# A change to a kernel

A Trainium2 kernel in raw Bass. Each change is traced through the code before it is run; then its result is given, and at the end why.

## The inputs

From the reference program:

~~~python
kernel_name = 'mk_conv_preact_d2_conv_nchw256_r4_2b1e96'
~~~

The reference program's inputs, by name, type and shape:

~~~text
x: float32 [32, 64, 56, 56]
L0_conv_dw_weight: float32 [64, 1, 3, 3]
L0_conv_prelu1_a: float32 [64]
L0_conv_bn1_gamma: float32 [64]
L0_conv_bn1_beta: float32 [64]
L0_conv_bn1_mean: float32 [64]
L0_conv_bn1_var: float32 [64]
L0_conv_pw_weight: float32 [64, 64]
L0_conv_prelu2_a: float32 [64]
L0_conv_bn2_gamma: float32 [64]
L0_conv_bn2_beta: float32 [64]
L0_conv_bn2_mean: float32 [64]
L0_conv_bn2_var: float32 [64]
L1_conv_W: float32 [576, 64]
L1_conv_b: float32 [576]
~~~

## The kernel

This version passes the check below.

~~~python
from contextlib import ExitStack
import concourse.bass as bass
from concourse import mybir
F32 = mybir.dt.float32
BF16 = mybir.dt.bfloat16
FP16 = mybir.dt.float16
U32 = mybir.dt.uint32
ALU = mybir.AluOpType
ACT = mybir.ActivationFunctionType
AX = mybir.AxisListType
P = 128
RING = 4
EPS = 1e-5
def preact_involution_kernel(nc, x, dw, a1, gam1, bet1, mu1, var1, pw, a2, gam2, bet2, mu2, var2, W, b, out):
    B, C, H, WD = x.shape
    KK = 9
    NPIX = H * WD
    TILES = B * C // P
    ROWS = 7
    CH = ROWS * WD
    CHUNKS = H // ROWS
    QUARTERS = CHUNKS // 2
    QP = 2 * CH
    QR = 2 * ROWS
    HP, WP = H + 2, WD + 2
    UNITS = QUARTERS * KK
    SLOTS = 3
    ADDS = 4
    N_GROUP = 2 * NPIX
    assert P == 2 * C and TILES % RING == 0 and UNITS % SLOTS == 0 and CH <= 512
    x_t = x.rearrange("(n s) c h w -> n (s c) (h w)", s=2)
    out_t = out.rearrange("(n s) c h w -> n (s c) (h w)", s=2)
    with ExitStack() as ctx:
        def sb(name, shape, dt):
            return ctx.enter_context(nc.sbuf_tensor(name, shape, dt))
        def sem(name):
            return ctx.enter_context(nc.semaphore(name))
        xb = sb("xb", [P, RING, NPIX], F32)
        signs = sb("signs", [P, HP, WP], BF16)
        q = sb("q", [P, 2, HP, WP], F32)
        mirror = sb("mirror", [P, 2, QUARTERS, ROWS, WP], F32)
        unused = sb("unused", [P, NPIX], BF16)
        ab = sb("ab", [P, 2, 2, CH], BF16)
        prod = sb("prod", [P, 2, KK, QP], F32)
        ob = sb("ob", [P, 2, QP], F32)
        st = sb("st", [P, RING, 28], F32)
        ident = sb("ident", [P, P], FP16)
        ident_bf = sb("ident_bf", [P, P], BF16)
        pw_k = sb("pw_k", [P, P], BF16)
        dw_diag = sb("dw_diag", [P, KK, P], BF16)
        pw_block = sb("pw_block", [P, P], BF16)
        pw_a = sb("pw_a", [P, P], BF16)
        pw_b = sb("pw_b", [P, P], BF16)
        ident_sg = sb("ident_sg", [P, P], BF16)
        pw_a_sg = sb("pw_a_sg", [P, P], BF16)
        pw_b_sg = sb("pw_b_sg", [P, P], BF16)
        ident_f32 = sb("ident_f32", [P, P], F32)
        w_t = sb("w_t", [P, KK, C], F32)
        bias = sb("bias", [P, KK], F32)
        col = sb("col", [P, 30], F32)
        minus_half = sb("minus_half", [P, 2], F32)
        minus_k_terms = sb("minus_k_terms", [P, 1], BF16)
        dws = sb("dws", [P, KK], F32)
        RAW = KK * C + C + 2 * KK + 10
        raw = prod[:, 0, 0, 0:RAW]
        LARGE = KK * C + KK
        w_raw, b_raw = raw[:, 0:KK * C], raw[:, KK * C:LARGE]
        pw_raw, dw_raw = raw[:, LARGE:LARGE + C], raw[:, LARGE + C:LARGE + C + KK]
        prm = raw[:, RAW - 10:RAW]
        tap_ps = ctx.enter_context(nc.psum_tensor("tap_ps", [P, SLOTS, 2, 512], F32))
        dw_ps = ctx.enter_context(nc.psum_tensor("dw_ps", [P, 512], F32))
        pw_ps = ctx.enter_context(nc.psum_tensor("pw_ps", [P, 512], F32))
        A1, GAM1, BET1, MU1, VAR1, A2, GAM2, BET2, MU2, VAR2 = range(10)
        (RS1, RS2,
         S1, SA, T1, S2, T2,
         SG, NTAU, A_SC, B_SC, A_BI, B_BI,
         HALF_T0, NEG_HALF_T0, KEEP_A, KEEP_B, STEP_A, STEP_B, W_A, W_B,
         TMP, VE1, VE2,
         SGD, NEG_D, S2_SG, NEG_K, NEG_DK, Z_BI) = range(30)
        SUM0, SH0, NM0, SQ0, SHV0, VAR0, RP0, R0, ZS, ZB, INVZ, RATIO, NEG_ZS, HALF_B = range(14)
        SUM1, SH1, NM1, SQ1, SHV1, VARIANCE1, RP1, QS, QB, B4, INV1, QS_ZS, MEAN1, CEN1 = range(14, 28)
        sums = sb("sums", [P, 2, CHUNKS], F32)
        scaled = sb("scaled", [P, CHUNKS], F32)
        def c_(n):
            return col[:, n:n + 1]
        def two(n):
            return col[:, n:n + 2]
        def p_(n):
            return prm[:, n:n + 1]
        params_in, bn2_in, weights_in = sem("params_in"), sem("bn2_in"), sem("weights_in")
        w_in, w_both_in = sem("w_in"), sem("w_both_in")
        ident_ready, pads_ready, half_ready = sem("ident_ready"), sem("pads_ready"), sem("half_ready")
        pool_set, dve_set, act_set = sem("pool_set"), sem("dve_set"), sem("act_set")
        var_eps_ready, rs_ready, signs_ready = sem("var_eps_ready"), sem("rs_ready"), sem("signs_ready")
        bias_ready, w_turned, pw_turned, k_ready, pwk_ready = sem("bias_ready"), sem("w_turned"), sem("pw_turned"), sem("k_ready"), sem("pwk_ready")
        consts_ready, w_copied = sem("consts_ready"), sem("w_copied")
        x_loaded = [sem(f"x_loaded{i}") for i in range(RING)]
        sum0_done, nm0_done, sq0_done, var0_done, r0_done = sem("sum0_done"), sem("nm0_done"), sem("sq0_done"), sem("var0_done"), sem("r0_done")
        signs_done, inv_z_done, ratio_done = sem("signs_done"), sem("inv_z_done"), sem("ratio_done")
        sum1_done, nm1_done, sq1_done, var1_done, r1_done = sem("sum1_done"), sem("nm1_done"), sem("sq1_done"), sem("var1_done"), sem("r1_done")
        shuffled = [sem(f"shuffled_{name}") for name in ("mean0", "var0", "mean1", "var1")]
        pow0_done, pow1_done, r0_step, r1_step = sem("pow0_done"), sem("pow1_done"), sem("r0_step"), sem("r1_step")
        last_summed = sem("last_summed")
        q_done, inverse_done, b4_done = sem("q_done"), sem("inverse_done"), sem("b4_done")
        mirrored = [sem("mirrored0"), sem("mirrored1")]
        dw_ready, ab_done, pw_ready, relu_done, h_ready, x1_done = (
            sem("dw_ready"), sem("ab_done"), sem("pw_ready"), sem("relu_done"), sem("h_ready"), sem("x1_done"))
        taps_ready, prod_done, added = sem("taps_ready"), sem("prod_done"), sem("added")
        folded, mean_added = sem("folded"), sem("mean_added")
        stored = [sem("stored0"), sem("stored1")]
        def wait(eng, s, value):
            if value > 0:
                eng.wait_ge(s, value)
        class Tile:
            def __init__(self, n):
                self.n, self.slot, self.par = n, n % RING, n % 2
                self.first, self.last = n == 0, n == TILES - 1
            def count(self, per, plus=0):
                return self.n * per + plus
            def rounds(self, per=16):
                return (self.n // RING + 1) * per
        def program(step):
            for i in range(-3, TILES + 1):
                step(*(Tile(i + d) if 0 <= i + d < TILES else None for d in range(-1, 4)))
        def due(u, delay, first, every, count, now, later):
            for piece in range(count):
                at = first + every * piece + delay
                tile = now if at < UNITS else later
                if tile and at % UNITS == u:
                    yield tile, piece
        def chunks_due(u, delay, mid, front):
            return due(u, delay, FIRST_CHUNK, CHUNK_EVERY, CHUNKS, front, mid)
        def quarters_due(u, delay, done, taps):
            return due(u, delay, KK, KK, QUARTERS, taps, done)
        def rows3(ap):
            return ap.rearrange("p (a b) -> p a b", b=WD)
        block = ctx.enter_context(nc.Block())
        @block.sync
        def _(sp):
            for n, v in enumerate((a1, gam1, bet1, mu1, var1)):
                sp.dma_start(prm[0:C, n:n + 1], v.rearrange("(c a) -> c a", a=1)).then_inc(params_in, 16)
            sp.dma_start(pw_raw[0:C, :], pw).then_inc(params_in, 16)
            sp.dma_start(dw_raw[0:C, :], dw.rearrange("c a i j -> c (a i j)")).then_inc(params_in, 16)
            sp.dma_start(xb[:, 0, :], x_t[0]).then_inc(x_loaded[0], 16)
            sp.dma_start(w_raw[0:C, :].rearrange("c (k i) -> c k i", k=KK), W.rearrange("(c k) i -> c k i", k=KK)).then_inc(w_in, 16)
            sp.dma_start(b_raw[0:C, :], b.rearrange("(c k) -> c k", k=KK)).then_inc(w_in, 16)
            sp.wait_ge(params_in, 16 * 7)
            sp.wait_ge(bn2_in, 16 * 5)
            sp.dma_start(raw[C:P, LARGE:RAW], raw[0:C, LARGE:RAW]).then_inc(weights_in, 16)
            sp.wait_ge(w_in, 16 * 2)
            sp.dma_start(raw[C:P, 0:LARGE], raw[0:C, 0:LARGE]).then_inc(w_both_in, 16)
            def store(t, qq):
                if t.last and qq == QUARTERS - 1:
                    sp.wait_ge(last_summed, 4)
                else:
                    wait(sp, added, t.count(4 * ADDS, ADDS * (qq + 1)))
                sp.dma_start(out_t[t.n, :, qq * QP:(qq + 1) * QP],
                             ob[:, qq % 2, :]).then_inc(stored[qq % 2], 16)
            def mirror_half(t, half):
                wait(sp, q_done, t.count(2, half + 1))
                for side in range(2):
                    own, other = slice(side * C, side * C + C), slice(P - C - side * C, P - side * C)
                    for qq in range(half * 2, half * 2 + 2):
                        first = (2 * qq + side) * ROWS + 1
                        sp.dma_start(mirror[own, t.par, qq, :, :], q[other, t.par, first:first + ROWS, :]).then_inc(mirrored[half], 16)
            def step(done, taps, mid, front, load):
                if load and not load.first:
                    wait(sp, q_done, load.count(2, -6))
                    sp.dma_start(xb[:, load.slot, :],
                                 x_t[load.n]).then_inc(x_loaded[load.slot], 16)
                for u in range(UNITS):
                    for t, qq in quarters_due(u, OUT_DELAY + 1, done, taps):
                        store(t, qq)
                    for half in range(2):
                        if mid and u == Q_AT[half] + 1:
                            if half == 0:
                                wait(sp, taps_ready, mid.count(UNITS, -UNITS))
                            mirror_half(mid, half)
            program(step)
            for s in stored:
                sp.wait_ge(s, 16 * 2 * TILES)
        @block.gpsimd
        def _(pool):
            pool.memset(minus_half[:], -0.5).then_inc(pool_set, 1)
            pool.memset(ident[:], 0.0).then_inc(pool_set, 1)
            for n, v in enumerate((a2, gam2, bet2, mu2, var2)):
                pool.dma_start(prm[0:C, 5 + n:6 + n], v.rearrange("(c a) -> c a", a=1)).then_inc(bn2_in, 16)
            pool.memset(pw_block[:], 0.0).then_inc(half_ready, 1)
            pool.wait_ge(pool_set, 2)
            pool.affine_select(out=ident[:], in_=ident[:], compare_op=ALU.not_equal, fill=1.0, base=0,
                               pattern=[[-1, P]], channel_multiplier=1).then_inc(ident_ready, 1)
            pool.wait_ge(var_eps_ready, 1)
            pool.tensor_tensor(col[:, RS1:RS2 + 1], col[:, VE1:VE2 + 1], minus_half[:], ALU.pow).then_inc(rs_ready, 1)
            pool.wait_ge(consts_ready, 1)
            def s_(t, n):
                return st[:, t.slot, n:n + 1]
            def rstd(t, shuf, own, other, var, var_done, power, pow_done):
                wait(pool, shuf, t.count(1, 1))
                pool.tensor_scalar(s_(t, var), s_(t, own), s_(t, other), EPS * N_GROUP, ALU.add, ALU.add).then_inc(var_done, 1)
                wait(pool, var_done, t.count(1, 1))
                pool.tensor_tensor(s_(t, power), s_(t, var), minus_half[:, 0:1], ALU.pow).then_inc(pow_done, 1)
            def rstd0(t):
                rstd(t, shuffled[1], SQ0, SHV0, VAR0, var0_done, RP0, pow0_done)
            def rstd1(t):
                rstd(t, shuffled[3], SQ1, SHV1, VARIANCE1, var1_done, RP1, pow1_done)
            def add(dst, a, c):
                return pool.tensor_tensor(dst, a, c, ALU.add).then_inc(added, 1)
            def products(qq):
                return [prod[:, qq % 2, n, :] for n in range(KK)]
            def fold(t, qq):
                wait(pool, prod_done, t.count(UNITS, KK * qq + KK - 1))
                pool.dma_start(prod[:, qq % 2, 0:4, :], prod[:, qq % 2, 4:8, :], accum_op=ALU.add,
                               max_dma_last_dim=4 * QP).then_inc(folded, 16)
            def add23(t, qq):
                pr = products(qq)
                pool.wait_ge(folded, t.count(16 * 4, 16 * (qq + 1)))
                add(pr[2], pr[2], pr[3])
            def add01(t, qq):
                pr = products(qq)
                add(pr[0], pr[0], pr[1])
            def add02(t, qq):
                pr = products(qq)
                pool.wait_ge(added, t.count(4 * ADDS, ADDS * qq + 2))
                add(pr[0], pr[0], pr[2])
            def final(t, qq):
                pr = products(qq)
                wait(pool, mean_added, t.count(4, qq + 1))
                wait(pool, stored[qq % 2], t.count(16 * 2, 16 * (qq // 2)))
                wait(pool, added, t.count(4 * ADDS, ADDS * qq + 3))
                add(ob[:, qq % 2, :], pr[8], pr[0])
            def step(done, taps, mid, front, load):
                for u in range(UNITS):
                    for what, delay in ((fold, 0), (add23, ADD23_DELAY), (add01, ADD01_DELAY), (add02, ADD02_DELAY),
                                        (final, OUT_DELAY)):
                        for t, qq in quarters_due(u, delay, done, taps):
                            if not (t.last and qq == QUARTERS - 1):
                                what(t, qq)
                    if front and u == R0_AT:
                        rstd0(front)
                    if mid and u == R1_AT:
                        rstd1(mid)
            program(step)
        @block.tensor
        def _(pe):
            pe.wait_ge(ident_ready, 1)
            pe.wait_ge(signs_ready, 3)
            pe.matmul(dw_ps[:, 0:P], pw_block[:], ident_bf[:], start=True, stop=True)
            pe.matmul(dw_ps[:, P:2 * P], pw_block[:], ident_sg[:], start=True, stop=True).then_inc(pw_turned, 1)
            pe.wait_ge(pwk_ready, 1)
            pe.matmul(pw_ps[:, 0:1], pw_k[:], minus_k_terms[:], start=True, stop=True).then_inc(k_ready, 1)
            pe.wait_ge(consts_ready, 1)
            def turn_w():
                pe.wait_ge(bias_ready, 1)
                for k in range(KK):
                    for side in range(2):
                        own = slice(side * C, side * C + C)
                        last = pe.matmul(tap_ps[own, 0, k // 8, (k % 8) * C:(k % 8) * C + C], w_raw[own, k * C:k * C + C],
                                         ident_f32[own, own], start=True, stop=True)
                last.then_inc(w_turned, 1)
            def unit(t, u):
                qq, k = divmod(u, KK)
                wait(pe, prod_done, t.count(UNITS, u + 1 - SLOTS))
                for half in range(2):
                    if u == half * UNITS // 2:
                        pe.wait_ge(mirrored[half], t.count(64, 64))
                for out_side in range(2):
                    for side in range(2):
                        own, to = slice(side * C, side * C + C), slice(out_side * C, out_side * C + C)
                        first = (2 * qq + side) * ROWS + 1
                        moving = q[own, t.par, first:first + ROWS, 1:1 + WD] if side == out_side else mirror[own, t.par, qq, :, 1:1 + WD]
                        mm = pe.matmul(rows3(tap_ps[to, u % SLOTS, side, 0:CH]), w_t[own, k, :], moving, start=True, stop=True)
                mm.then_inc(taps_ready, 1)
            def depthwise(t, c, taps):
                if c == 0 and taps.start == 0:
                    pe.wait_ge(signs_done, t.count(1, 1))
                if taps.start == 0:
                    wait(pe, ab_done, t.count(CHUNKS, c))
                for k in taps:
                    dy, dx = divmod(k, 3)
                    for side in range(2):
                        own = slice(side * C, side * C + C)
                        mm = pe.matmul(rows3(dw_ps[own, 0:CH]), dw_diag[own, k, own],
                                       signs[own, c * ROWS + dy:c * ROWS + dy + ROWS, dx:dx + WD],
                                       start=(k == 0), stop=(k == KK - 1))
                if taps.stop == KK:
                    mm.then_inc(dw_ready, 1)
            def pointwise(t, c):
                pe.wait_ge(ab_done, t.count(CHUNKS, c + 1))
                wait(pe, x1_done, t.count(CHUNKS, c))
                for n, pw_n in enumerate((pw_a, pw_b)):
                    for side in range(2):
                        own = slice(side * C, side * C + C)
                        mm = pe.matmul(pw_ps[own, 0:CH], pw_n[own, own], ab[own, c % 2, n, :], start=(n == 0), stop=(n == 1))
                mm.then_inc(pw_ready, 1)
            def add_h(t, c):
                pe.wait_ge(relu_done, t.count(CHUNKS, c + 1))
                for n, pw_n in enumerate((pw_a_sg, pw_b_sg)):
                    for side in range(2):
                        own = slice(side * C, side * C + C)
                        mm = pe.matmul(pw_ps[own, 0:CH], pw_n[own, own], ab[own, c % 2, n, :], start=False, stop=(n == 1),
                                       skip_group_check=True)
                mm.then_inc(h_ready, 1)
            def step(done, taps, mid, front, load):
                for u in range(UNITS):
                    if mid and mid.first and u == TURN_AT:
                        turn_w()
                    if taps and taps.first and u == 0:
                        pe.wait_ge(w_copied, 1)
                    if taps:
                        unit(taps, u)
                    for t, c in chunks_due(u, 0, mid, front):
                        depthwise(t, c, range(0, 5))
                    for t, c in chunks_due(u, 1, mid, front):
                        depthwise(t, c, range(5, KK))
                    for t, c in chunks_due(u, PW_DELAY, mid, front):
                        pointwise(t, c)
                    for t, c in chunks_due(u, ADD_H_DELAY, mid, front):
                        add_h(t, c)
            program(step)
        @block.scalar
        def _(act):
            def acts(o, i, f, **kw):
                return nc.scalar.activation(o, i, f, **kw)
            act.wait_ge(weights_in, 16)
            act.wait_ge(half_ready, 1)
            acts(dws[:], dw_raw, ACT.Sign).then_inc(act_set, 1)
            acts(pw_block[0:C, 0:C], pw_raw[0:C, :], ACT.Sign)
            acts(pw_block[C:P, C:P], pw_raw[C:P, :], ACT.Sign).then_inc(signs_ready, 1)
            def s_(t, n):
                return st[:, t.slot, n:n + 1]
            def conv_act(t, c):
                act.wait_ge(dw_ready, t.count(CHUNKS, c + 1))
                wait(act, h_ready, t.count(CHUNKS, c - 1))
                acts(ab[:, c % 2, 0, :], dw_ps[:, 0:CH], ACT.Sign, scale=c_(A_SC), bias=c_(A_BI))
                acts(ab[:, c % 2, 1, :], dw_ps[:, 0:CH], ACT.Sign, scale=c_(B_SC), bias=c_(B_BI)).then_inc(ab_done, 1)
            def relu_act(t, c):
                act.wait_ge(pw_ready, t.count(CHUNKS, c + 1))
                acts(pw_ps[:, 0:CH], pw_ps[:, 0:CH], ACT.Relu, scale=c_(NEG_D), bias=c_(NEG_DK)).then_inc(relu_done, 1)
            def sum0(t):
                act.wait_ge(x_loaded[t.slot], t.rounds())
                wait(act, sq1_done, t.count(1, -1))
                acts(unused[:], xb[:, t.slot, :], ACT.Copy, scale=-1.0 / N_GROUP, accum_out=s_(t, SUM0)).then_inc(sum0_done, 1)
            def square0(t):
                act.wait_ge(shuffled[0], t.count(1, 1))
                acts(s_(t, NM0), s_(t, SUM0), ACT.Identity, bias=s_(t, SH0)).then_inc(nm0_done, 1)
                act.wait_ge(nm0_done, t.count(1, 1))
                acts(unused[:], xb[:, t.slot, :], ACT.Square, bias=s_(t, NM0), accum_out=s_(t, SQ0)).then_inc(sq0_done, 1)
            def sum1(t):
                act.wait_ge(x1_done, t.count(CHUNKS, CHUNKS))
                wait(act, sum1_done, t.count(1, 0))
                acts(scaled[:], sums[:, t.par, :], ACT.Identity, scale=s_(t, NEG_ZS), bias=s_(t, HALF_B),
                     accum_out=s_(t, SUM1)).then_inc(sum1_done, 1)
            def square1(t, front):
                act.wait_ge(shuffled[2], t.count(1, 1))
                acts(s_(t, NM1), s_(t, SUM1), ACT.Identity, bias=s_(t, SH1)).then_inc(nm1_done, 1)
                act.wait_ge(nm1_done, t.count(2, 1))
                acts(s_(t, CEN1), s_(t, ZB), ACT.Identity, bias=s_(t, NM1)).then_inc(nm1_done, 1)
                act.wait_ge(nm1_done, t.count(2, 2))
                if front:
                    act.wait_ge(sq0_done, front.count(1, 1))
                else:
                    wait(act, sq1_done, t.count(1, 0))
                acts(unused[:], xb[:, t.slot, :], ACT.Square, scale=s_(t, ZS), bias=s_(t, CEN1), accum_out=s_(t, SQ1)).then_inc(sq1_done, 1)
            def sign0(t):
                wait(act, dw_ready, t.count(CHUNKS))
                acts(signs[:, 1:1 + H, 1:1 + WD], rows3(xb[:, t.slot, :]), ACT.Sign, bias=s_(t, NM0)).then_inc(signs_done, 1)
            def scales0(t):
                act.wait_ge(pow0_done, t.count(1, 1))
                acts(s_(t, R0), s_(t, RP0), ACT.Copy, scale=float(N_GROUP) ** 0.5)
                acts(s_(t, ZS), s_(t, RP0), ACT.Copy, scale=float(N_GROUP) ** 0.5, bias=1.0).then_inc(r0_step, 1)
                act.wait_ge(r0_step, t.count(1, 1))
                acts(s_(t, ZB), s_(t, NM0), ACT.Identity, scale=s_(t, R0), bias=c_(Z_BI))
                acts(s_(t, NEG_ZS), s_(t, ZS), ACT.Copy, scale=-1.0 / N_GROUP).then_inc(r0_done, 1)
                act.wait_ge(r0_done, t.count(1, 1))
                acts(s_(t, HALF_B), s_(t, ZB), ACT.Copy, scale=-0.5 / CHUNKS)
            def q_pass(t):
                if t.first:
                    act.wait_ge(bias_ready, 1)
                act.wait_ge(pow1_done, t.count(1, 1))
                acts(s_(t, QS), s_(t, RP1), ACT.Copy, scale=float(N_GROUP) ** 0.5).then_inc(r1_step, 1)
                acts(s_(t, MEAN1), s_(t, NM1), ACT.Copy, scale=-1.0)
                act.wait_ge(r1_step, t.count(1, 1))
                acts(s_(t, QS_ZS), s_(t, QS), ACT.Copy, scale=s_(t, ZS))
                acts(s_(t, QB), s_(t, CEN1), ACT.Copy, scale=s_(t, QS)).then_inc(r1_done, 1)
                act.wait_ge(r1_done, t.count(1, 1))
                wait(act, prod_done, t.count(UNITS, -UNITS))
            def q_half(t, half):
                a, z = half * H // 2, (half + 1) * H // 2
                acts(q[:, t.par, 1 + a:1 + z, 1:1 + WD], rows3(xb[:, t.slot, :])[:, a:z, :], ACT.Identity,
                     scale=s_(t, QS_ZS), bias=s_(t, QB)).then_inc(q_done, 1)
            def centre_bias(t):
                act.wait_ge(inverse_done, t.count(1, 1))
                acts(s_(t, B4), s_(t, INV1), ACT.Identity, bias=bias[:, 4:5]).then_inc(b4_done, 1)
            def add_mean(t, qq):
                act.wait_ge(prod_done, t.count(UNITS, KK * qq + KK))
                acts(prod[:, qq % 2, 8, :], prod[:, qq % 2, 8, :], ACT.Identity, bias=s_(t, MEAN1)).then_inc(mean_added, 1)
            sum0(Tile(0))
            square0(Tile(0))
            act.wait_ge(pads_ready, 2)
            sign0(Tile(0))
            act.wait_ge(consts_ready, 1)
            def step(done, taps, mid, front, load):
                for u in range(UNITS):
                    for t, qq in quarters_due(u, MEAN_DELAY, done, taps):
                        add_mean(t, qq)
                    for t, c in chunks_due(u, AB_DELAY, mid, front):
                        conv_act(t, c)
                    for t, c in chunks_due(u, PW_DELAY, mid, front):
                        relu_act(t, c)
                    if front:
                        for at, what in ((SUM0_AT, sum0), (SQUARE0_AT, square0), (SIGN0_AT, sign0), (SCALES0_AT, scales0)):
                            if u == at and not (front.first and what is not scales0):
                                what(front)
                    if mid and u == SUM1_AT:
                        sum1(mid)
                    if mid and u == B4_AT + 1:
                        centre_bias(mid)
                    if mid and u == SQUARE1_AT:
                        square1(mid, front)
                    if mid and u == Q_AT[0]:
                        q_pass(mid)
                    for half in range(2):
                        if mid and u == Q_AT[half]:
                            q_half(mid, half)
            program(step)
        @block.vector
        def _(dve):
            v = nc.vector
            steps = [0]
            def then(ins):
                steps[0] += 1
                ins.then_inc(dve_set, 1)
                dve.wait_ge(dve_set, steps[0])
            def s_(t, n):
                return st[:, t.slot, n:n + 1]
            PAIR = [i ^ 1 for i in range(32)]
            def shuffle(t, ready, own, other, shuf):
                wait(dve, ready, t.count(1, 1))
                v.stream_shuffle(s_(t, other), s_(t, own), PAIR).then_inc(shuf, 1)
            def mean0(t):
                shuffle(t, sum0_done, SUM0, SH0, shuffled[0])
            def var0(t):
                shuffle(t, sq0_done, SQ0, SHV0, shuffled[1])
            def mean1(t):
                shuffle(t, sum1_done, SUM1, SH1, shuffled[2])
            def var1(t):
                shuffle(t, sq1_done, SQ1, SHV1, shuffled[3])
            v.memset(signs[:], 0.0).then_inc(pads_ready, 1)
            v.memset(q[:], 0.0).then_inc(pads_ready, 1)
            dve.wait_ge(weights_in, 16)
            v.tensor_scalar(c_(VE1), p_(VAR1), EPS, None, ALU.add)
            v.tensor_scalar(c_(VE2), p_(VAR2), EPS, None, ALU.add).then_inc(var_eps_ready, 1)
            dve.wait_ge(ident_ready, 1)
            then(v.tensor_scalar(c_(SGD), p_(A2), 1.0, -2.0, ALU.is_gt, ALU.mult))
            then(v.tensor_scalar(c_(SGD), c_(SGD), 1.0, None, ALU.add))
            v.tensor_scalar(ident_sg[:], ident[:], c_(SGD), None, ALU.mult).then_inc(signs_ready, 1)
            v.tensor_copy(ident_bf[:], ident[:]).then_inc(signs_ready, 1)
            dve.wait_ge(act_set, 1)
            for k in range(KK):
                v.tensor_scalar(dw_diag[:, k, :], ident[:], dws[:, k:k + 1], None, ALU.mult)
            dve.wait_ge(rs_ready, 1)
            for g, be, mu, rs, s, t in ((GAM1, BET1, MU1, RS1, S1, T1), (GAM2, BET2, MU2, RS2, S2, T2)):
                then(v.tensor_tensor(c_(s), p_(g), c_(rs), ALU.mult))
                then(v.tensor_tensor(c_(TMP), c_(s), p_(mu), ALU.mult))
                then(v.tensor_tensor(c_(t), p_(be), c_(TMP), ALU.subtract))
            then(v.tensor_tensor(c_(SA), c_(S1), p_(A1), ALU.mult))
            mean0(Tile(0))
            then(v.tensor_scalar(c_(SG), c_(S1), 0.0, 2.0, ALU.is_ge, ALU.mult))
            then(v.tensor_scalar(c_(SG), c_(SG), -1.0, None, ALU.add))
            then(v.tensor_scalar(c_(NTAU), c_(SA), 0.0, -2.0, ALU.is_ge, ALU.mult))
            then(v.tensor_scalar(c_(NTAU), c_(NTAU), 1.0, None, ALU.add))
            then(v.tensor_tensor(two(A_SC), two(S1), two(SG), ALU.mult))
            then(v.tensor_scalar(two(A_BI), two(SG), c_(T1), None, ALU.mult))
            then(v.tensor_scalar(c_(HALF_T0), c_(T1), 0.0, 0.5, ALU.is_equal, ALU.mult))
            v.tensor_scalar(c_(NEG_HALF_T0), c_(HALF_T0), -1.0, None, ALU.mult)
            v.tensor_scalar(two(KEEP_A), two(A_BI), 0.0, None, ALU.is_le)
            v.tensor_scalar(c_(TMP), c_(HALF_T0), -1.0, 1.0, ALU.mult, ALU.add)
            then(v.tensor_scalar(two(STEP_A), two(A_SC), 0.0, c_(HALF_T0), ALU.not_equal, ALU.mult))
            v.tensor_scalar(two(W_A), two(SG), c_(TMP), None, ALU.mult)
            v.scalar_tensor_tensor(c_(A_BI), c_(A_SC), c_(NEG_HALF_T0), c_(A_BI), ALU.mult, ALU.add)
            then(v.scalar_tensor_tensor(c_(B_BI), c_(B_SC), c_(HALF_T0), c_(B_BI), ALU.mult, ALU.add))
            v.tensor_tensor(two(A_SC), two(A_SC), two(KEEP_A), ALU.mult)
            v.tensor_tensor(two(STEP_A), two(STEP_A), two(SG), ALU.mult)
            then(v.tensor_scalar(c_(NEG_K), c_(T1), 0.0, None, ALU.is_gt))
            then(v.scalar_tensor_tensor(c_(NEG_K), c_(T1), 0.0, c_(NEG_K), ALU.is_lt, ALU.subtract))
            then(v.tensor_tensor(c_(NEG_K), c_(NEG_K), c_(STEP_A), ALU.add))
            then(v.tensor_tensor(minus_k_terms[:], c_(NEG_K), c_(STEP_B), ALU.add))
            then(v.tensor_scalar(c_(NEG_D), p_(A2), -1.0, None, ALU.add))
            then(v.tensor_tensor(c_(NEG_D), c_(NEG_D), c_(SGD), ALU.mult))
            v.tensor_tensor(c_(S2_SG), c_(S2), c_(SGD), ALU.mult)
            dve.wait_ge(pw_turned, 1)
            v.tensor_copy(pw_k[:], dw_ps[:, 0:P]).then_inc(pwk_ready, 1)
            v.tensor_scalar(pw_a[:], dw_ps[:, 0:P], c_(W_A), None, ALU.mult)
            v.tensor_scalar(pw_b[:], dw_ps[:, 0:P], c_(W_B), None, ALU.mult)
            v.tensor_scalar(pw_a_sg[:], dw_ps[:, P:2 * P], c_(W_A), None, ALU.mult)
            v.tensor_scalar(pw_b_sg[:], dw_ps[:, P:2 * P], c_(W_B), None, ALU.mult)
            dve.wait_ge(k_ready, 1)
            then(v.tensor_copy(c_(NEG_K), pw_ps[:, 0:1]))
            v.tensor_tensor(c_(NEG_DK), c_(NEG_D), c_(NEG_K), ALU.mult)
            then(v.tensor_tensor(c_(TMP), c_(NEG_K), c_(S2), ALU.mult))
            v.tensor_tensor(c_(Z_BI), c_(T2), c_(TMP), ALU.add).then_inc(consts_ready, 1)
            dve.wait_ge(consts_ready, 1)
            dve.wait_ge(pads_ready, 2)
            var0(Tile(0))
            dve.wait_ge(w_both_in, 16)
            v.tensor_copy(ident_f32[:], ident[:])
            v.tensor_copy(bias[:], b_raw).then_inc(bias_ready, 1)
            def copy_w():
                dve.wait_ge(w_turned, 1)
                v.tensor_copy(w_t[:, 0:8, :].rearrange("p k c -> p (k c)"), tap_ps[:, 0, 0, :])
                v.tensor_copy(w_t[:, 8, :], tap_ps[:, 0, 1, 0:C]).then_inc(w_copied, 1)
            def inv_z(t):
                dve.wait_ge(r0_step, t.count(1, 1))
                v.reciprocal(s_(t, INVZ), s_(t, ZS)).then_inc(inv_z_done, 1)
            def ratio(t):
                dve.wait_ge(inv_z_done, t.count(1, 1))
                v.tensor_tensor(s_(t, RATIO), s_(t, INVZ), c_(S2_SG), ALU.mult).then_inc(ratio_done, 1)
            def x1_sum(t, c):
                if c == 0:
                    dve.wait_ge(ratio_done, t.count(1, 1))
                dve.wait_ge(h_ready, t.count(CHUNKS, c + 1))
                xc = xb[:, t.slot, c * CH:(c + 1) * CH]
                v.scalar_tensor_tensor(xc, pw_ps[:, 0:CH], s_(t, RATIO), xc, ALU.mult, ALU.add,
                                       accum_out=sums[:, t.par, c:c + 1]).then_inc(x1_done, 1)
            def centre_bias(t):
                wait(dve, r1_step, t.count(1, 1))
                v.reciprocal(s_(t, INV1), s_(t, QS)).then_inc(inverse_done, 1)
            def product(t, u):
                qq, k = divmod(u, KK)
                n = PLACE[k]
                dy, dx = divmod(k, 3)
                if u == 0:
                    dve.wait_ge(q_done, t.count(2, 2))
                if u == 4:
                    dve.wait_ge(b4_done, t.count(1, 1))
                if k == 0:
                    wait(dve, folded, t.count(16 * 4, 16 * (qq - 1)))
                elif n in FREED:
                    wait(dve, added, t.count(4 * ADDS, ADDS * (qq - 2) + FREED[n]))
                dve.wait_ge(taps_ready, t.count(UNITS, u + 1))
                r = qq * QR + dy
                v.scalar_tensor_tensor(
                    prod[:, qq % 2, n, :].rearrange("p (j a b) -> p j a b", j=2, b=WD),
                    tap_ps[:, u % SLOTS, :, 0:CH].rearrange("p j (a b) -> p j a b", b=WD),
                    s_(t, B4) if k == 4 else bias[:, k:k + 1],
                    q[:, t.par, r:r + QR, dx:dx + WD].rearrange("p (j a) b -> p j a b", j=2),
                    ALU.add, ALU.mult).then_inc(prod_done, 1)
            def last_quarter(t):
                b_ = (QUARTERS - 1) % 2
                pr = prod[:, b_, :, :]
                dve.wait_ge(prod_done, t.count(UNITS, UNITS))
                v.tensor_tensor(pr[:, 0:4, :], pr[:, 0:4, :], pr[:, 4:8, :], ALU.add).then_inc(last_summed, 1)
                dve.wait_ge(last_summed, 1)
                v.tensor_tensor(pr[:, 0:2, :], pr[:, 0:2, :], pr[:, 2:4, :], ALU.add).then_inc(last_summed, 1)
                dve.wait_ge(last_summed, 2)
                v.tensor_tensor(pr[:, 0, :], pr[:, 0, :], pr[:, 1, :], ALU.add).then_inc(last_summed, 1)
                dve.wait_ge(last_summed, 3)
                dve.wait_ge(mean_added, t.count(4, QUARTERS))
                dve.wait_ge(stored[b_], t.count(16 * 2, 16))
                v.tensor_tensor(ob[:, b_, :], pr[:, 8, :], pr[:, 0, :], ALU.add).then_inc(last_summed, 1)
            def step(done, taps, mid, front, load):
                for u in range(UNITS):
                    if mid and mid.first and u == TURN_AT + 2:
                        copy_w()
                    for t, c in chunks_due(u, X1_DELAY, mid, front):
                        x1_sum(t, c)
                    if taps:
                        product(taps, u)
                    for at, who, what in ((MEAN0_AT, front, mean0), (VAR0_AT, front, var0), (MEAN1_AT, mid, mean1),
                                          (VAR1_AT, mid, var1), (B4_AT, mid, centre_bias),
                                          (INV_Z_AT, front, inv_z), (RATIO_AT, front, ratio)):
                        if u == at and who and not (who.first and what in (mean0, var0)):
                            what(who)
            program(step)
            last_quarter(Tile(TILES - 1))
FIRST_CHUNK = 13
CHUNK_EVERY = 4
PW_DELAY = 6
AB_DELAY = 2
X1_DELAY = 9
ADD_H_DELAY = 8
TURN_AT = 27
SUM0_AT = 1
MEAN0_AT = 1
SQUARE0_AT = 5
VAR0_AT = 7
R0_AT = 9
SIGN0_AT = 9
SCALES0_AT = 14
INV_Z_AT = 19
RATIO_AT = 20
SUM1_AT = 18
MEAN1_AT = 15
SQUARE1_AT = 18
VAR1_AT = 21
R1_AT = 23
Q_AT = (23, 26)
B4_AT = 29
MEAN_DELAY = 2
ADD23_DELAY = 8
ADD01_DELAY = 9
ADD02_DELAY = 10
OUT_DELAY = 14
PLACE = (4, 5, 6, 7, 3, 1, 2, 0, 8)
FREED = {3: 1, 1: 2, 2: 3, 0: 4, 8: 4}
_INS = ["x", "L0_conv_dw_weight", "L0_conv_prelu1_a", "L0_conv_bn1_gamma", "L0_conv_bn1_beta", "L0_conv_bn1_mean",
        "L0_conv_bn1_var", "L0_conv_pw_weight", "L0_conv_prelu2_a", "L0_conv_bn2_gamma", "L0_conv_bn2_beta",
        "L0_conv_bn2_mean", "L0_conv_bn2_var", "L1_conv_W", "L1_conv_b"]
def kernel(**inputs):
    import numpy as _np
    import concourse.bacc as _bacc
    from concourse import mybir as _mybir
    from concourse.bass_utils import run_bass_kernel_spmd as _run
    nc = _bacc.Bacc("TRN2", target_bir_lowering=False, num_devices=1)
    arrays, args = {}, []
    for name in _INS:
        a = _np.ascontiguousarray(inputs[name])
        arrays[f"in_{name}_dram"] = a
        args.append(nc.dram_tensor(f"in_{name}_dram", a.shape, _mybir.dt.from_np(a.dtype), kind="ExternalInput").ap())
    shape = inputs["x"].shape
    args.append(nc.dram_tensor("out_0_dram", shape, _mybir.dt.from_np(_np.dtype("float32")), kind="ExternalOutput").ap())
    preact_involution_kernel(nc, *args)
    r = _run(nc, [arrays], core_ids=[0])
    return r.results[0]["out_0_dram"]
~~~

## The check

Each version is built for the chip and then run in the instruction-level simulator with its race detector on. The run must end, and the outputs must be finite and agree with the reference within bounds. A version can fail by a data race, a semaphore race, a deadlock, NaN or inf, wrong values, a read of memory that it has not written, or a refusal by the build. The simulator fills memory that was never written with NaN and refuses most reads of bytes that still belong to an earlier tile.

## Change 1, to the kernel above

~~~diff
--- before.py
+++ after.py
@@ -26,6 +26,9 @@
     UNITS = QUARTERS * KK
     SLOTS = 3
     ADDS = 4
+    BUFS = 3
+    PLANES = 8
+    PAIR_K = KK - 1
     N_GROUP = 2 * NPIX
     assert P == 2 * C and TILES % RING == 0 and UNITS % SLOTS == 0 and CH <= 512
     x_t = x.rearrange("(n s) c h w -> n (s c) (h w)", s=2)
@@ -41,7 +44,7 @@
         mirror = sb("mirror", [P, 2, QUARTERS, ROWS, WP], F32)
         unused = sb("unused", [P, NPIX], BF16)
         ab = sb("ab", [P, 2, 2, CH], BF16)
-        prod = sb("prod", [P, 2, KK, QP], F32)
+        prod = sb("prod", [P, BUFS, PLANES, QP], F32)
         ob = sb("ob", [P, 2, QP], F32)
         st = sb("st", [P, RING, 28], F32)
         ident = sb("ident", [P, P], FP16)
@@ -106,7 +109,7 @@
         dw_ready, ab_done, pw_ready, relu_done, h_ready, x1_done = (
             sem("dw_ready"), sem("ab_done"), sem("pw_ready"), sem("relu_done"), sem("h_ready"), sem("x1_done"))
         taps_ready, prod_done, added = sem("taps_ready"), sem("prod_done"), sem("added")
-        folded, mean_added = sem("folded"), sem("mean_added")
+        folded, paired = sem("folded"), sem("paired")
         stored = [sem("stored0"), sem("stored1")]
         def wait(eng, s, value):
             if value > 0:
@@ -122,6 +125,10 @@
         def program(step):
             for i in range(-3, TILES + 1):
                 step(*(Tile(i + d) if 0 <= i + d < TILES else None for d in range(-1, 4)))
+        def quarter(t, qq):
+            return t.n * QUARTERS + qq
+        def planes(g):
+            return [prod[:, g % BUFS, n, :] for n in range(PLANES)]
         def due(u, delay, first, every, count, now, later):
             for piece in range(count):
                 at = first + every * piece + delay
@@ -131,7 +138,7 @@
         def chunks_due(u, delay, mid, front):
             return due(u, delay, FIRST_CHUNK, CHUNK_EVERY, CHUNKS, front, mid)
         def quarters_due(u, delay, done, taps):
-            return due(u, delay, KK, KK, QUARTERS, taps, done)
+            return due(u, delay, 0, KK, QUARTERS, taps, done)
         def rows3(ap):
             return ap.rearrange("p (a b) -> p a b", b=WD)
         block = ctx.enter_context(nc.Block())
@@ -153,7 +160,7 @@
                 if t.last and qq == QUARTERS - 1:
                     sp.wait_ge(last_summed, 4)
                 else:
-                    wait(sp, added, t.count(4 * ADDS, ADDS * (qq + 1)))
+                    wait(sp, added, ADDS * (quarter(t, qq) + 1))
                 sp.dma_start(out_t[t.n, :, qq * QP:(qq + 1) * QP],
                              ob[:, qq % 2, :]).then_inc(stored[qq % 2], 16)
             def mirror_half(t, half):
@@ -205,32 +212,35 @@
                 rstd(t, shuffled[3], SQ1, SHV1, VARIANCE1, var1_done, RP1, pow1_done)
             def add(dst, a, c):
                 return pool.tensor_tensor(dst, a, c, ALU.add).then_inc(added, 1)
-            def products(qq):
-                return [prod[:, qq % 2, n, :] for n in range(KK)]
             def fold(t, qq):
-                wait(pool, prod_done, t.count(UNITS, KK * qq + KK - 1))
-                pool.dma_start(prod[:, qq % 2, 0:4, :], prod[:, qq % 2, 4:8, :], accum_op=ALU.add,
-                               max_dma_last_dim=4 * QP).then_inc(folded, 16)
-            def add23(t, qq):
-                pr = products(qq)
-                pool.wait_ge(folded, t.count(16 * 4, 16 * (qq + 1)))
-                add(pr[2], pr[2], pr[3])
-            def add01(t, qq):
-                pr = products(qq)
-                add(pr[0], pr[0], pr[1])
-            def add02(t, qq):
-                pr = products(qq)
-                pool.wait_ge(added, t.count(4 * ADDS, ADDS * qq + 2))
-                add(pr[0], pr[0], pr[2])
+                g = quarter(t, qq)
+                wait(pool, prod_done, KK * g + 6)
+                pool.dma_start(prod[:, g % BUFS, 3:6, :], prod[:, g % BUFS, 0:3, :], accum_op=ALU.add,
+                               max_dma_last_dim=6 * QP).then_inc(folded, 16)
+            def add67(t, qq):
+                g = quarter(t, qq)
+                pr = planes(g)
+                pool.wait_ge(paired, g + 1)
+                add(pr[6], pr[6], pr[7])
+            def add45(t, qq):
+                g = quarter(t, qq)
+                pr = planes(g)
+                pool.wait_ge(folded, 16 * (g + 1))
+                add(pr[4], pr[4], pr[5])
+            def add36(t, qq):
+                g = quarter(t, qq)
+                pr = planes(g)
+                pool.wait_ge(added, ADDS * g + 1)
+                add(pr[3], pr[3], pr[6])
             def final(t, qq):
-                pr = products(qq)
-                wait(pool, mean_added, t.count(4, qq + 1))
+                g = quarter(t, qq)
+                pr = planes(g)
                 wait(pool, stored[qq % 2], t.count(16 * 2, 16 * (qq // 2)))
-                wait(pool, added, t.count(4 * ADDS, ADDS * qq + 3))
-                add(ob[:, qq % 2, :], pr[8], pr[0])
+                pool.wait_ge(added, ADDS * g + 3)
+                add(ob[:, qq % 2, :], pr[3], pr[4])
             def step(done, taps, mid, front, load):
                 for u in range(UNITS):
-                    for what, delay in ((fold, 0), (add23, ADD23_DELAY), (add01, ADD01_DELAY), (add02, ADD02_DELAY),
+                    for what, delay in ((fold, FOLD_DELAY), (add67, ADD67_DELAY), (add45, ADD45_DELAY), (add36, ADD36_DELAY),
                                         (final, OUT_DELAY)):
                         for t, qq in quarters_due(u, delay, done, taps):
                             if not (t.last and qq == QUARTERS - 1):
@@ -259,7 +269,11 @@
                 last.then_inc(w_turned, 1)
             def unit(t, u):
                 qq, k = divmod(u, KK)
-                wait(pe, prod_done, t.count(UNITS, u + 1 - SLOTS))
+                before = t.count(UNITS, u - SLOTS)
+                if before % KK == PAIR_K:
+                    wait(pe, paired, before // KK + 1)
+                else:
+                    wait(pe, prod_done, before + 1)
                 for half in range(2):
                     if u == half * UNITS // 2:
                         pe.wait_ge(mirrored[half], t.count(64, 64))
@@ -391,9 +405,6 @@
             def centre_bias(t):
                 act.wait_ge(inverse_done, t.count(1, 1))
                 acts(s_(t, B4), s_(t, INV1), ACT.Identity, bias=bias[:, 4:5]).then_inc(b4_done, 1)
-            def add_mean(t, qq):
-                act.wait_ge(prod_done, t.count(UNITS, KK * qq + KK))
-                acts(prod[:, qq % 2, 8, :], prod[:, qq % 2, 8, :], ACT.Identity, bias=s_(t, MEAN1)).then_inc(mean_added, 1)
             sum0(Tile(0))
             square0(Tile(0))
             act.wait_ge(pads_ready, 2)
@@ -401,8 +412,6 @@
             act.wait_ge(consts_ready, 1)
             def step(done, taps, mid, front, load):
                 for u in range(UNITS):
-                    for t, qq in quarters_due(u, MEAN_DELAY, done, taps):
-                        add_mean(t, qq)
                     for t, c in chunks_due(u, AB_DELAY, mid, front):
                         conv_act(t, c)
                     for t, c in chunks_due(u, PW_DELAY, mid, front):
@@ -527,37 +536,44 @@
                 v.reciprocal(s_(t, INV1), s_(t, QS)).then_inc(inverse_done, 1)
             def product(t, u):
                 qq, k = divmod(u, KK)
-                n = PLACE[k]
                 dy, dx = divmod(k, 3)
                 if u == 0:
                     dve.wait_ge(q_done, t.count(2, 2))
                 if u == 4:
                     dve.wait_ge(b4_done, t.count(1, 1))
+                g = quarter(t, qq)
                 if k == 0:
-                    wait(dve, folded, t.count(16 * 4, 16 * (qq - 1)))
-                elif n in FREED:
-                    wait(dve, added, t.count(4 * ADDS, ADDS * (qq - 2) + FREED[n]))
+                    wait(dve, folded, 16 * (g - BUFS + 1))
+                if k == 3:
+                    wait(dve, added, ADDS * (g - BUFS + 1))
                 dve.wait_ge(taps_ready, t.count(UNITS, u + 1))
                 r = qq * QR + dy
+                psum = tap_ps[:, u % SLOTS, :, 0:CH]
+                place = psum if k == PAIR_K else prod[:, g % BUFS, k, :].rearrange("p (j n) -> p j n", j=2)
                 v.scalar_tensor_tensor(
-                    prod[:, qq % 2, n, :].rearrange("p (j a b) -> p j a b", j=2, b=WD),
-                    tap_ps[:, u % SLOTS, :, 0:CH].rearrange("p j (a b) -> p j a b", b=WD),
+                    place.rearrange("p j (a b) -> p j a b", b=WD),
+                    psum.rearrange("p j (a b) -> p j a b", b=WD),
                     s_(t, B4) if k == 4 else bias[:, k:k + 1],
                     q[:, t.par, r:r + QR, dx:dx + WD].rearrange("p (j a) b -> p j a b", j=2),
                     ALU.add, ALU.mult).then_inc(prod_done, 1)
+            def pair(t, qq):
+                g = quarter(t, qq)
+                dve.wait_ge(prod_done, KK * (g + 1))
+                into = prod[:, g % BUFS, PLANES - 1, :].rearrange("p (j n) -> p j n", j=2)
+                v.scalar_tensor_tensor(into, tap_ps[:, (KK * g + PAIR_K) % SLOTS, :, 0:CH], s_(t, MEAN1), into,
+                                       ALU.add, ALU.add).then_inc(paired, 1)
             def last_quarter(t):
-                b_ = (QUARTERS - 1) % 2
-                pr = prod[:, b_, :, :]
-                dve.wait_ge(prod_done, t.count(UNITS, UNITS))
-                v.tensor_tensor(pr[:, 0:4, :], pr[:, 0:4, :], pr[:, 4:8, :], ALU.add).then_inc(last_summed, 1)
+                ob_n, g = (QUARTERS - 1) % 2, quarter(t, QUARTERS - 1)
+                pr = prod[:, g % BUFS, :, :]
+                dve.wait_ge(paired, g + 1)
+                v.tensor_tensor(pr[:, 0:3, :], pr[:, 0:3, :], pr[:, 3:6, :], ALU.add).then_inc(last_summed, 1)
                 dve.wait_ge(last_summed, 1)
-                v.tensor_tensor(pr[:, 0:2, :], pr[:, 0:2, :], pr[:, 2:4, :], ALU.add).then_inc(last_summed, 1)
+                v.tensor_tensor(pr[:, 0:2, :], pr[:, 0:2, :], pr[:, 6:8, :], ALU.add).then_inc(last_summed, 1)
                 dve.wait_ge(last_summed, 2)
                 v.tensor_tensor(pr[:, 0, :], pr[:, 0, :], pr[:, 1, :], ALU.add).then_inc(last_summed, 1)
                 dve.wait_ge(last_summed, 3)
-                dve.wait_ge(mean_added, t.count(4, QUARTERS))
-                dve.wait_ge(stored[b_], t.count(16 * 2, 16))
-                v.tensor_tensor(ob[:, b_, :], pr[:, 8, :], pr[:, 0, :], ALU.add).then_inc(last_summed, 1)
+                dve.wait_ge(stored[ob_n], t.count(16 * 2, 16))
+                v.tensor_tensor(ob[:, ob_n, :], pr[:, 2, :], pr[:, 0, :], ALU.add).then_inc(last_summed, 1)
             def step(done, taps, mid, front, load):
                 for u in range(UNITS):
                     if mid and mid.first and u == TURN_AT + 2:
@@ -566,6 +582,8 @@
                         x1_sum(t, c)
                     if taps:
                         product(taps, u)
+                    for t, qq in quarters_due(u, KK, done, taps):
+                        pair(t, qq)
                     for at, who, what in ((MEAN0_AT, front, mean0), (VAR0_AT, front, var0), (MEAN1_AT, mid, mean1),
                                           (VAR1_AT, mid, var1), (B4_AT, mid, centre_bias),
                                           (INV_Z_AT, front, inv_z), (RATIO_AT, front, ratio)):
@@ -596,13 +614,11 @@
 R1_AT = 23
 Q_AT = (23, 26)
 B4_AT = 29
-MEAN_DELAY = 2
-ADD23_DELAY = 8
-ADD01_DELAY = 9
-ADD02_DELAY = 10
-OUT_DELAY = 14
-PLACE = (4, 5, 6, 7, 3, 1, 2, 0, 8)
-FREED = {3: 1, 1: 2, 2: 3, 0: 4, 8: 4}
+FOLD_DELAY = 6
+ADD67_DELAY = 11
+ADD45_DELAY = 18
+ADD36_DELAY = 20
+OUT_DELAY = 22
 _INS = ["x", "L0_conv_dw_weight", "L0_conv_prelu1_a", "L0_conv_bn1_gamma", "L0_conv_bn1_beta", "L0_conv_bn1_mean",
         "L0_conv_bn1_var", "L0_conv_pw_weight", "L0_conv_prelu2_a", "L0_conv_bn2_gamma", "L0_conv_bn2_beta",
         "L0_conv_bn2_mean", "L0_conv_bn2_var", "L1_conv_W", "L1_conv_b"]
~~~

### Trace

1. Hunks in order.
- Constants: `BUFS = 3`, `PLANES = 8`, `PAIR_K = 8`.
- `prod` goes from [P,2,9,QP] to [P,3,8,QP] F32.
- Semaphore `mean_added` goes and `paired` comes. Helpers `quarter` and `planes` are added. `quarters_due` starts at 0 instead of KK.
- SP: `store` waits `added` at `ADDS * (quarter(t, qq) + 1)`.
- Pool: `fold` becomes planes 3:6 += 0:3, and the adds become `add67`, `add45`, `add36`, `final`, with new delays 6, 11, 18, 20, 22.
- PE: `unit` waits on `paired` where the reused slot held k = 8.
- ACT: `add_mean` is removed.
- DVE: product k goes to plane k, and k = 8 goes in place in `tap_ps`. `pair` is new and `last_quarter` is rewritten.

2. Shapes. `mirror_half` covers quarters 0..3, so QUARTERS = 4, CHUNKS = 8 and H = 56. With WD = 56: CH = 392, QP = 784, UNITS = 36, NPIX = 3136. C = 64.

3. Space per partition. xb 50176, signs 6728, q 26912, mirror 12992, unused 6272, ab 3136, prod 75264, ob 6272, st 448. The fp16/bf16 squares take 768 + 2304 + 1536, ident_f32 512, w_t 2304, and small ones about 298. The total is about 195922 bytes, under the roughly 208 KiB usable. `RAW` = 668 fits in plane 0 (784).

4. Does product k = 0, now in plane 0, overwrite `raw` too early? Product (0,0) waits `taps_ready`, behind `w_copied`, which is behind `w_turned`, the last PE read of `w_raw`. ACT's reads are covered by `act_set` and by `signs_ready` through `pw_turned`. DVE's reads of `prm` are covered by its own wait for `consts_ready`, and its read of `b_raw` by `bias_ready`, which PE waits for ahead of `w_turned`, for which DVE waits in `copy_w`. Closed.

5. PSUM write by k = 8. The output is F32, two runs of 392 in two banks of one slot, and DVE may write 4-byte dtypes there. It has one PSUM input, with `q` as the SBUF input. `pair` reads `tap_ps[:, (KK * g + PAIR_K) % SLOTS, ...]`. 9g+8 mod 3 = 2, and u = 9qq+8 also gives 2. It first waits `prod_done` at 9(g+1). Only one of its inputs is in PSUM. Closed.

6. PE reuse of slot 2. At t = 0, u = 2, before = -1, so -1 % 9 = 8 and the wait value is -1//9+1 = 0, skipped. At u = 11, before = 8, so the wait is `paired` ≥ 1. `pair(0)` is issued at u = 9, ahead of product 11, so there is no cycle. For qq = 3, at = 36, which falls on `done` at u = 0, after product 0 of the next tile; PE needs it only at u = 2. Closed.

7. MEAN1 is now read by DVE. ACT writes it in `q_pass`, before the `q_half` instructions that raise `q_done`. DVE waits `q_done` 2(t+1) at u = 0. The slot is reused four tiles later. Closed.

8. The fold. `fold(g)` is issued at u = 9g+6 (tile-relative) after `wait(pool, prod_done, KK * g + 6)`, so planes 0..5 are complete. The first waits for its completion are `add45`, `pool.wait_ge(folded, 16 * (g + 1))`, at 9g+18, and product k = 0 of g+3, `wait(dve, folded, 16 * (g - BUFS + 1))`. Is another fold in flight by then?

9. Pool queue for tile 0: u = 6 `fold(0)`; u = 11 `add67(0)`, which waits only `paired` ≥ 1; u = 15 `fold(1)`, which waits `prod_done` ≥ 15; u = 18 `add45(0)`, which waits `folded` ≥ 16. Products 0..14 have g = 0 or 1, so their `folded` wait values are ≤ 0 and skipped. `pair(0)` waits `prod_done` only. Nothing orders completion of `fold(0)` before the issue of `fold(1)`, and both raise `folded` by 16.

10. A middle trip, g = 5. `fold(6)` is issued at 9·5+15. The latest `folded` wait before it on Pool is `add45(4)`, for 80, which is folds 0..4. The DVE products of g = 6 wait for 64. `fold(5)` is still unordered with `fold(6)`, so the overlap recurs in every quarter.

11. Does queue order save it? The Trainium skill's page "DMA: Bandwidth & Descriptors" says two DMAs in flight on one semaphore can fill each other's count, since each engine posts its own +1, and calls for one semaphore per in-flight slot. It also denies ordering between two DMAs through one queue. So `folded` ≥ 16 can be met partly by increments of `fold(1)`. Before the change the wait in `add23` came 8 units after a fold and the next fold came 9 units after, so only one was in flight.

12. The unchanged code guards this elsewhere. `mirror` has two parities, yet `mirror_half` is preceded by `wait(sp, taps_ready, mid.count(UNITS, -UNITS))`, which puts PE's previous wait on `mirrored` before new increments. `stored` is also split in two. The suspicion about `folded` stands: different increments can meet one wait.

13. The counts of `added`. Delays 11, 18, 20, 22 with a period of 9 give `add67(0)` at 11, `add45(0)` at 18, then at u = 20 both `add67(1)` and `add36(0)`. The tuple order places `add67` first. The counts are: add67(0) = 1, add45(0) = 2, add67(1) = 3, add36(0) = 4, final(0) = 5.

14. `final(0)` waits `ADDS * g + 3` = 3, which is `add67(1)`, not `add36(0)`, whose pr[3] it reads. `store(0)` waits `added` ≥ 4, which is met by `add36(0)` while `final(0)` is the fifth increment. SP may therefore read `ob[:, 0, :]` before or during its write. That is a data race as well. In steady state `final(g)` is count 4g+5 against a store wait of 4g+4.

15. Product k = 3 waits `ADDS * (g - BUFS + 1)`. For g = 3 that is 4, while `final(0)`, which reads planes 3 and 4, is count 5. This is one short for the same reason. Planes 0..2 need only the fold, so the k = 0 wait names the right quarter apart from the shared count.

16. `last_quarter`: planes 0:3 + 3:6, then 0:2 + 6:8, then 0+1, then 2+0. That sums all eight planes, and k = 8 and the mean are in plane 7. Four increments match `sp.wait_ge(last_summed, 4)`. The last quarter's `fold` is skipped, so its planes are not summed twice. The arithmetic is right.

17. Ranking. Two faults hold by construction. The `folded` wait in `add45(0)` at u = 18 has increments of two unordered DMAs on it. The `added` miscount bites from `final(0)` and `store(0)`, at u = 22 and 23. The first is met earlier in the program, and it needs no data overlap to be reported. The forecast is a semaphore race on `folded`, with a data race on `ob` or plane 3 as the close alternative, should the detector accept same-queue DMA completions as ordered.

Verdict before the run: it fails with a semaphore race (chance of passing: 4 in 100).

### Result

The version failed with a semaphore race.

~~~text
SemaphoreRace: Pool (I-438) waits for semaphore $161 folded >= 16, which can be met by Pool (I-428) (incremented it to 16) and also by Pool (I-436) (incremented it to 32): on hardware the wait may pass after either.
~~~

## Trying a fix

Steps 9 and 11 found it: add45(0)'s `folded` >= 16 is I-428, fold(0), or I-436, fold(1), reaching 32. One semaphore per `prod` buffer, counted g // BUFS, separates them. Steps 13 to 15 found the `added` slip; `ADD67_DELAY = 14` keeps each quarter's four adds together.

~~~diff
--- before.py
+++ after.py
@@ -110,5 +110,5 @@
             sem("dw_ready"), sem("ab_done"), sem("pw_ready"), sem("relu_done"), sem("h_ready"), sem("x1_done"))
         taps_ready, prod_done, added = sem("taps_ready"), sem("prod_done"), sem("added")
-        folded, paired = sem("folded"), sem("paired")
+        folded, paired = [sem(f"folded{n}") for n in range(BUFS)], sem("paired")
         stored = [sem("stored0"), sem("stored1")]
         def wait(eng, s, value):
@@ -217,5 +217,5 @@
                 wait(pool, prod_done, KK * g + 6)
                 pool.dma_start(prod[:, g % BUFS, 3:6, :], prod[:, g % BUFS, 0:3, :], accum_op=ALU.add,
-                               max_dma_last_dim=6 * QP).then_inc(folded, 16)
+                               max_dma_last_dim=6 * QP).then_inc(folded[g % BUFS], 16)
             def add67(t, qq):
                 g = quarter(t, qq)
@@ -226,5 +226,5 @@
                 g = quarter(t, qq)
                 pr = planes(g)
-                pool.wait_ge(folded, 16 * (g + 1))
+                pool.wait_ge(folded[g % BUFS], 16 * (g // BUFS + 1))
                 add(pr[4], pr[4], pr[5])
             def add36(t, qq):
@@ -544,5 +544,5 @@
                 g = quarter(t, qq)
                 if k == 0:
-                    wait(dve, folded, 16 * (g - BUFS + 1))
+                    wait(dve, folded[g % BUFS], 16 * (g // BUFS))
                 if k == 3:
                     wait(dve, added, ADDS * (g - BUFS + 1))
@@ -616,5 +616,5 @@
 B4_AT = 29
 FOLD_DELAY = 6
-ADD67_DELAY = 11
+ADD67_DELAY = 14
 ADD45_DELAY = 18
 ADD36_DELAY = 20
~~~

Fold g + 3 follows product k = 0 of its quarter, which waits for fold g, so each semaphore has one fold in flight. The adds fall at 9g + 14, 18, 20 and 22, and the next quarter starts at 9g + 23, so counts 4g + 1 to 4g + 4 match every `added` wait. Two more semaphores are needed. The remaining risk is a hidden fault in the `paired` path or the last quarter; both recount cleanly. Chance of passing: 90 in 100.

The patched version passed the check.

The pass bears out the split of `folded` and the regrouped adds together (not run on a chip). The patch cures the race. The `added` miscount was never reported, so `ADD67_DELAY = 14` is not proven alone. What it gives up is the issue of `add67(g + 1)` ahead of `add36(g)` and `final(g)`. All the folds still share one queue, and `fold(g + 1)` can still overlap `fold(g)`.

## Why change 1 failed

The rule is in the message and in the Trainium skill's "DMA: Bandwidth & Descriptors": each of 16 engines posts its own +1, so a later DMA can fill an earlier count. Before the change, `add23`'s wait on Pool preceded the next fold, which was thus ordered after that wait. A chip could be harmed too, since `add45` could read planes 4 and 5 before the accumulate lands (not run).

The trace in hindsight. The forecast of step 17 was right, and steps 9 and 11 decided it.

Step 10 is false in "so the overlap recurs in every quarter". The last quarter of the last tile has no fold, because of `if not (t.last and qq == QUARTERS - 1)`, as step 16 itself says.

Step 12 credits the wrong wait. For tile n, `wait(sp, taps_ready, mid.count(UNITS, -UNITS))` asks for 36(n - 1), which covers the units of tiles up to n - 2 and is skipped for n = 1, while PE's previous wait on `mirrored` is that of tile n - 1. It guards the reuse of the parity buffer. The order against PE's wait comes through `q_done`: `q_pass(n)` needs `var1(n)`, which DVE issues at u = 21 after product 21 of tile n - 1.

The result settles the doubt in step 17: the detector does not take same-queue DMA completions as ordered. The miscount of `added` in steps 13 to 15 recounts correctly but was not reported.

To carry over. When a change lengthens the delay between issuing a DMA and waiting for it, compare that delay with the spacing of DMAs on the same semaphore. If a second can be issued before the first is known complete and a wait counts only the first, order the second after that wait or after the first's completion, or give each in-flight buffer its own semaphore. A shared counter of interleaved adds must be recounted in issue order.
